# A change to a kernel

A Trainium2 kernel in Tile for eight cores. Each change is traced through the code before it is run; then its result is given, and at the end why.

## The inputs

From the reference program:

~~~python
kernel_name = 'mk_seq_postln_d1_jaxref_r4_c0cd9e'
~~~

The reference program's inputs, by name, type and shape, before any split over the cores:

~~~text
L0_attn_x: bfloat16 [8, 512, 256]
L0_attn_w_qkv: bfloat16 [768, 256]
L0_attn_w_proj: bfloat16 [256, 256]
L0_attn_q_norm_w: bfloat16 [16]
L0_attn_k_norm_w: bfloat16 [16]
L0_ffn_norm_weight: bfloat16 [256]
L0_ffn_router_w: bfloat16 [8, 256]
L0_ffn_sw1: bfloat16 [256, 1024]
L0_ffn_sb1: bfloat16 [1024]
L0_ffn_sw2: bfloat16 [1024, 256]
L0_ffn_sb2: bfloat16 [256]
L0_ffn_ew1: bfloat16 [8, 256, 1024]
L0_ffn_eb1: bfloat16 [8, 1024]
L0_ffn_ew2: bfloat16 [8, 1024, 256]
L0_ffn_eb2: bfloat16 [8, 256]
~~~

## The kernel

This version passes the check below.

~~~python
import ml_dtypes
import numpy as np
from concourse import mybir, bass
from concourse.libnrt import PhysicalAddress, get_dma_mask_from_physical, logical_to_physical_core_id
BF = mybir.dt.bfloat16
F32 = mybir.dt.float32
U32 = mybir.dt.uint32
I32 = mybir.dt.int32
ENGINES = [mybir.EngineType.PE, mybir.EngineType.Activation, mybir.EngineType.DVE, mybir.EngineType.Pool]
ACT = mybir.ActivationFunctionType
ALU = mybir.AluOpType
AX = mybir.AxisListType
T = 512
D = 256
NH = 16
HD = 16
H = 1024
E = 8
NT = 4
C = 96
NC = E * C // 128
SAFE = 10.0
def input_shard_spec():
    return {"L0_attn_x": (("core_a", "core_b", "hbm"), None, None)}
def _consts():
    eye = np.eye(128)
    perm = np.zeros((128, 128))
    for f in range(128):
        i = f % 16
        if i < 8:
            perm[f + 8, f] = 1.0
        else:
            perm[f - 8, f] = 1.0
    p = np.arange(128)
    bones = (p[:, None] // 16 == p[None, :] // 16).astype(np.float64)
    upper = np.triu(np.ones((128, 128)), k=1)
    ones = np.ones((128, 128))
    sel = np.zeros((128, 256))
    for f in range(128):
        sel[f % 16, f] = 1.0
        sel[(f + 8) % 16, 128 + f] = 1.0
    iota = np.broadcast_to(np.arange(1, C + 1), (128, C))
    cb = np.concatenate([eye, perm, bones, upper, ones, sel, iota], axis=1)
    freqs = 32.0 ** (-np.arange(0, HD, 2, dtype=np.float64) / HD)
    ang = freqs[(p % 16) % 8][:, None] * np.arange(T)[None, :]
    cs = np.concatenate([np.cos(ang), np.sin(ang) * np.where(p % 16 < 8, -1.0, 1.0)[:, None]], axis=1)
    small = np.zeros((128, 16))
    small[:, 0] = 1e-6
    small[:, 1] = 1e-5
    small[:, 2] = 1e-13
    small[:, 3] = np.where((p // 16) % 2 == 0, 0.0, -30000.0)
    small[:, 4] = np.where((p // 16) % 2 == 1, 0.0, -30000.0)
    small[:, 5:7] = small[:, 3:5] / -30000.0
    small[:, 8:16] = np.arange(8)[None, :]
    cf = np.concatenate([small, eye], axis=1)
    bf = ml_dtypes.bfloat16
    return cb.astype(bf), cs.astype(bf), np.ascontiguousarray(cf.astype(np.float32))
def kernel(tc, ins, outs):
    nc = tc.nc
    cb, cs, cf = _consts()
    cb_d = nc.inline_tensor(cb, name="const_b")
    cs_d = nc.inline_tensor(cs, name="const_cs")
    cf_d = nc.inline_tensor(cf, name="const_f")
    with tc.sbuf_pool(name="cst", bufs=1) as cst, tc.sbuf_pool(name="wk", bufs=2) as wk, tc.sbuf_pool(name="pp", bufs=4) as pp, tc.sbuf_pool(name="hp", bufs=8) as hp:
        body(nc, tc, ins, outs[0], (cb_d, cs_d, cf_d), cst, wk, pp, hp)
def drain(g):
    for _ in g:
        pass
def wait(n):
    for _ in range(n):
        yield
def body(nc, tc, ins, out, consts, cst, wk, pp, hp):
    pid = nc.sync.partition_id()
    nc.scalar.preload_act_table_set("natural_log_exp_and_others")
    cb = cst.tile([128, 896 + C], BF, name="cb")
    cs = cst.tile([128, 2, T], BF, name="cs")
    wrow = cst.tile([1, 2, HD], BF, name="wrow")
    cf = cst.tile([128, 144], F32, name="cf")
    x_sb = cst.tile([128, NT, D], BF, name="x_sb")
    wqkv = cst.tile([128, 6, D], BF, name="wqkv")
    wproj = cst.tile([128, 2, D], BF, name="wproj")
    wcol = cst.tile([16, 2], BF, name="wcol")
    nwb = cst.tile([128, D], BF, name="nwb")
    nc.scalar.dma_start(out=wqkv[:], in_=ins["L0_attn_w_qkv"].rearrange("(n p) d -> p n d", p=128))
    nc.sync.dma_start(out=cb[:, 0:256], in_=consts[0][:, 0:256])
    nc.sync.dma_start(out=x_sb[:], in_=ins["L0_attn_x"][0].rearrange("(n p) d -> p n d", p=128))
    nc.sync.dma_start(out=cb[:, 256:896 + C], in_=consts[0][:, 256:896 + C])
    nc.sync.dma_start(out=cf[:], in_=consts[2][:])
    nc.sync.dma_start(out=wcol[:, 0:1], in_=ins["L0_attn_q_norm_w"][:].unsqueeze(1))
    nc.sync.dma_start(out=wcol[:, 1:2], in_=ins["L0_attn_k_norm_w"][:].unsqueeze(1))
    nc.sync.dma_start(out=wrow[:, 0, :], in_=ins["L0_attn_q_norm_w"][:].unsqueeze(0))
    nc.sync.dma_start(out=wrow[:, 1, :], in_=ins["L0_attn_k_norm_w"][:].unsqueeze(0))
    nc.sync.dma_start(out=cs[:].rearrange("p a t -> p (a t)"), in_=consts[1][:])
    nc.sync.dma_start(out=wproj[:], in_=ins["L0_attn_w_proj"].rearrange("(n p) d -> p n d", p=128))
    nc.sync.dma_start(out=nwb[:], in_=ins["L0_ffn_norm_weight"][:].unsqueeze(0).broadcast_to([128, D]))
    rw = cst.tile([E, D], BF, name="rw")
    nc.sync.dma_start(out=rw[:], in_=ins["L0_ffn_router_w"][:, :])
    bias1 = cst.tile([72, 128], BF, name="bias1")
    nc.sync.dma_start(out=bias1[0:64, :], in_=ins["L0_ffn_eb1"].rearrange("e (b p) -> (e b) p", p=128))
    nc.sync.dma_start(out=bias1[64:72, :], in_=ins["L0_ffn_sb1"].rearrange("(b p) -> b p", p=128))
    b2 = cst.tile([E + 1, D], BF, name="b2")
    nc.sync.dma_start(out=b2[0:E, :], in_=ins["L0_ffn_eb2"][:, :])
    nc.sync.dma_start(out=b2[E:E + 1, :], in_=ins["L0_ffn_sb2"][:].unsqueeze(0))
    w1a = cst.tile([128, E + 1, 2, H], BF, name="w1a")
    w2a = cst.tile([128, E + 1, 8, D], BF, name="w2a")
    w1 = [w1a[:, e] for e in range(E + 1)]
    w2 = [w2a[:, e] for e in range(E + 1)]
    for e in [E] + list(range(E)):
        s2 = ins["L0_ffn_sw2"] if e == E else ins["L0_ffn_ew2"][e]
        nc.sync.dma_start(out=w2[e], in_=s2.rearrange("(k p) h -> p k h", p=128))
    for e in [E] + list(range(E)):
        s1 = ins["L0_ffn_sw1"] if e == E else ins["L0_ffn_ew1"][e]
        nc.sync.dma_start(out=w1[e], in_=s1.rearrange("(k p) h -> p k h", p=128))
    ident = cb[:, 0:128]
    perm = cb[:, 128:256]
    bones = cb[:, 256:384]
    upper = cb[:, 384:512]
    ones = cb[:, 512:640]
    iotac = cb[:, 896:896 + C]
    iota8 = cf[:, 8:16]
    ident32 = cf[:, 16:144]
    eps_qk = cf[:, 0:1]
    eps_ln = cf[:, 1:2]
    eps2 = cf[:, 1:3]
    warm = cst.tile([128, 512], BF, name="warm")
    nc.vector.memset(warm[:], 1.0)
    zero = cst.tile([128, 128], BF, name="zero")
    nc.vector.memset(zero[:], 0.0)
    vaug = cst.tile([128, NT, NH, 17], BF, name="vaug")
    nc.gpsimd.memset(vaug[:, :, :, 16:17], 1.0)
    comb = cst.tile([128, NT, E + 1], BF, name="comb")
    nc.gpsimd.memset(comb[:, :, E:E + 1], 1.0)
    xT = cst.tile([128, 2, T], BF, name="xT")
    wT = cst.tile([128, 2, 8, 128], BF, name="wT")
    wvT = cst.tile([128, 2, D], BF, name="wvT")
    wpT = cst.tile([128, 2, D], BF, name="wpT")
    qP = [cst.tile([128, 2, T], BF, name=f"qP{i}") for i in range(2)]
    kP = [cst.tile([128, 2, T], BF, name=f"kP{i}") for i in range(2)]
    rwT = cst.tile([128, 2, E], F32, name="rwT")
    b1T = cst.tile([128, 72], F32, name="b1T")
    nb1T = cst.tile([128, 72], F32, name="nb1T")
    bsel = cst.tile([128, E + 1, 8 * (E + 1) + 1], BF, name="bsel")
    nc.gpsimd.memset(bsel[:], 0.0)
    b2c = cst.tile([128, D], BF, name="b2c")
    nc.gpsimd.memset(b2c[:], 0.0)
    hT = cst.tile([128, 2, T], BF, name="hT")
    hn = cst.tile([128, NT, D], BF, name="hn")
    x1 = cst.tile([128, NT, D], F32, name="x1")
    rr1 = cst.tile([128, NT, 2], F32, name="rr1")
    mv = cst.tile([128, NT, 2], F32, name="mv")
    M = cst.tile([128, NT, E], BF, name="M")
    ps1 = cst.tile([128, NT, E], BF, name="ps1")
    Dm = 2 * [cst.tile([128, E * C], BF, name=f"Dm{t}") for t in range(2)]
    DT = 2 * [cst.tile([128, NC, 128], BF, name=f"DT{t}") for t in range(2)]
    cT = cst.tile([128, T], BF, name="cT")
    nc.gpsimd.memset(cT[:], 0.0)
    hS = cst.tile([128, 8, T], BF, name="hS")
    xg = [cst.tile([128, 2, E, C], BF, name=f"xg{i}") for i in range(2)]
    eo = [cst.tile([128, NC, D], BF, name=f"eo{i}") for i in range(2)]
    mine = [cst.tile([128, D], BF, name=f"mine{t}") for t in range(NT)]
    every = [cst.tile([128, 8, D], BF, name=f"every{t}") for t in range(NT)]
    with tc.psum_pool(name="psG", bufs=2) as psG, tc.psum_pool(name="psF", bufs=1) as psF:
        def gtile(shape, dt):
            return psG.tile(shape, dt, name="g")
        pools = {"f": psF, "e": psF}
        nf = [0]
        def ftile(shape, dt=F32, fixed=False):
            nf[0] += not fixed
            if pools["f"] is psF and 0 in routed and 1 not in live and nf[0] % 2:
                return gtile(shape, dt)
            if pools["f"] is psF or nf[0] % 3 == 0:
                return psF.tile(shape, dt, name="f")
            return pools["f"].tile(shape, dt, name="f")
        def etile(shape, dt=F32):
            return pools["e"].tile(shape, dt, name="f" if pools["e"] is psF else "e")
        po_now = []
        idle = []
        done = object()
        def dummy(n=1):
            for _ in range(n):
                if idle:
                    nc.tensor.matmul(idle[0][:], lhsT=zero[:, 0:E + 1], rhs=warm[:, 0:D], start=False, stop=False)
                else:
                    nc.tensor.matmul(po_now[0][:, 272:512], lhsT=ident, rhs=warm[:, 0:240], start=True, stop=True)
        left = [0]
        def filler(n, corr=True):
            for _ in range(n):
                if corr and left[0] > 1:
                    next(fill)
                else:
                    dummy()
        def front(psS):
            p = gtile([128, 512], F32)
            for i in range(6):
                nc.tensor.matmul(p[:], lhsT=warm[:, 0:128], rhs=warm[:], start=True, stop=True)
            ws = psS.tile([128, 2, 2, 4, 128], BF, name="s")
            order = (0, 2, 1, 3)
            for half in range(2):
                for k in range(2):
                    for c in range(2):
                        n = order[2 * half + c]
                        src = wqkv[:, n, k * 128:(k + 1) * 128]
                        nc.tensor.transpose(ws[:, half, k, 2 * c, :], src, ident)
                        nc.tensor.matmul(ws[:, half, k, 2 * c + 1, :], lhsT=src, rhs=perm, is_transpose=True, start=True, stop=True)
                if half == 0:
                    nc.vector.tensor_copy(wT[:, :, 0:4, :], ws[:, 0])
                    for k in range(2):
                        p = (gtile if k else ftile)([128, T], BF)
                        for t in range(NT):
                            nc.tensor.transpose(p[:, t * 128:(t + 1) * 128], x_sb[:, t, k * 128:(k + 1) * 128], ident)
                        (nc.vector.tensor_copy if k else nc.scalar.copy)(xT[:, k, :], p[:])
                else:
                    nc.scalar.copy(wT[:, :, 4:8, :], ws[:, 1])
            p = gtile([128, 2, 2], F32)
            nc.tensor.matmul(p[:, 0, :], lhsT=cb[0:16, 640:768], rhs=wcol[:], start=True, stop=True)
            nc.tensor.matmul(p[:, 1, :], lhsT=cb[0:16, 768:896], rhs=wcol[:], start=True, stop=True)
            wf = cst.tile([128, 2, 2], F32, name="wf")
            nc.vector.tensor_copy(wf[:], p[:])
            dst = [(qP, 0, 0), (kP, 0, 1), (qP, 1, 0), (kP, 1, 1)]
            def vpart():
                p = gtile([128, 2, D], BF)
                for k in range(2):
                    for n in range(2):
                        nc.tensor.transpose(p[:, k, n * 128:(n + 1) * 128], wqkv[:, 4 + n, k * 128:(k + 1) * 128], ident)
                nc.vector.tensor_copy(wvT[:], p[:])
            def project(c):
                s = psS.tile([128, 2, 512], F32, name="s")
                for r in range(2):
                    for k in range(2):
                        nc.tensor.matmul(s[:, r, :], lhsT=wT[:, k, 2 * c + r, :], rhs=xT[:, k, :], start=(k == 0), stop=(k == 1))
                sq = wk.tile([128, 512], BF, name="sq")
                nc.scalar.activation(sq[:], s[:, 0, :], ACT.Square)
                return s, sq
            def values(t):
                pv = gtile([128, D], F32)
                for k in range(2):
                    nc.tensor.matmul(pv[:], lhsT=xT[:, k, t * 128:(t + 1) * 128], rhs=wvT[:, k, :], start=(k == 0), stop=(k == 1))
                nc.vector.tensor_copy(vaug[:, t, :, 0:16], pv[:].rearrange("p (h d) -> p h d", d=HD))
            def terms(c, s):
                wi = dst[c][2]
                ts = []
                for r in range(2):
                    ts.append(wk.tile([128, 512], BF, name=f"t{r + 1}", bufs=3))
                    nc.vector.scalar_tensor_tensor(ts[r][:], s[:, r, :], wf[:, r, wi:wi + 1], cs[:, r, :], ALU.mult, ALU.mult)
                return ts
            def rms(c, sq):
                pss = ftile([128, 512])
                nc.tensor.matmul(pss[:], lhsT=bones, rhs=sq[:], start=True, stop=True)
                ln = wk.tile([128, 512], F32, name="ln", bufs=1)
                nc.scalar.activation(ln[:], pss[:], ACT.Ln, bias=eps_qk, scale=1.0 / HD)
                rs = wk.tile([128, 2, 512], BF, name="rs", bufs=3)
                if dst[c][0] is kP:
                    nc.scalar.activation(rs[:, 0, :], ln[:], ACT.Exp, scale=-0.5)
                    return [rs[:, 0, :]] * 2
                for par in range(2):
                    nc.scalar.activation(rs[:, par, :], ln[:], ACT.Exp, bias=cf[:, 3 + par:4 + par], scale=-0.5)
                return [rs[:, par, :] for par in range(2)]
            def rotate(c, ts, rs):
                outp, oc, _ = dst[c]
                spare = nc.gpsimd if c < 3 else nc.vector
                (nc.gpsimd if c < 2 else nc.vector).tensor_tensor(ts[0][:], ts[0][:], ts[1][:], ALU.add)
                nc.vector.tensor_tensor(outp[0][:, oc, :], ts[0][:], rs[0], ALU.mult)
                spare.tensor_tensor(outp[1][:, oc, :], ts[0][:], rs[1], ALU.mult)
            s, sq = project(0)
            ts = terms(0, s)
            vpart()
            for c in range(4):
                if c < 3:
                    s, sq_next = project(c + 1)
                filler(3 if c == 3 else 1, False)
                rs = rms(c, sq)
                if c < 3:
                    ts_next = terms(c + 1, s)
                rotate(c, ts, rs)
                filler(3 if c == 3 else 1, False)
                values(c)
                if c == 0:
                    bias_weights()
                if c == 1:
                    unsafe.append(scores_unsafe())
                filler(12 if c == 3 else 0, False)
                if c < 3:
                    ts, sq = ts_next, sq_next
        def scores_unsafe():
            w2m = wk.tile([1, 2, HD], F32, name="w2m", bufs=1)
            nc.vector.tensor_tensor(w2m[:], wrow[:], wrow[:], ALU.mult)
            top = wk.tile([1, 2], F32, name="top", bufs=1)
            nc.vector.tensor_reduce(out=top[:], in_=w2m[:], axis=AX.X, op=ALU.max)
            flag = cst.tile([1, 1], I32, name="flag_s")
            nc.vector.tensor_tensor(top[:, 0:1], top[:, 0:1], top[:, 1:2], ALU.mult)
            nc.vector.tensor_scalar(flag[:], top[:, 0:1], SAFE * SAFE, None, ALU.is_gt)
            return nc.values_load(flag[0:1, 0:1], engines=ENGINES, min_val=0, max_val=1)
        def subtract_max(psS):
            for par in range(2):
                nc.vector.tensor_scalar(kP[par][:], kP[par][:], cf[:, 6 - par:7 - par], cf[:, 5 + par:6 + par], ALU.mult, ALU.add)
                for c in range(2):
                    z = wk.tile([128, NT, 128], BF, name="t1", bufs=3)
                    nc.vector.memset(z[:], 0.0)
                    for qt in range(NT):
                        n = (qt + 1) * 128
                        for j in range(4):
                            s = psS.tile([128, 2, 512], F32, name="s")
                            nc.tensor.matmul(s[:, 0, 0:n], lhsT=qP[par][32 * j:32 * j + 32, c, n - 128:n], rhs=kP[par][32 * j:32 * j + 32, c, 0:n],
                                             start=True, stop=True, tile_position=(32 * j, 0))
                            L = wk.tile([128, 512], F32, name="ln", bufs=1)
                            nc.scalar.copy(L[:, 0:n], s[:, 0, 0:n])
                            nc.gpsimd.affine_select(L[:, n - 128:n], L[:, n - 128:n], pattern=[[-1, 128]], compare_op=ALU.is_ge, fill=-1e30, base=0, channel_multiplier=1)
                            mx = wk.tile([128, 1], F32, name="mx")
                            nc.vector.tensor_reduce(out=mx[:], in_=L[:, 0:n], axis=AX.X, op=ALU.max)
                            f = 32 * j + 16 * (1 - par)
                            nc.vector.tensor_scalar(z[:, qt, f:f + 1], mx[:], -1.0, None, ALU.mult)
                    p = gtile([128, NT, 128], BF)
                    for qt in range(NT):
                        nc.tensor.transpose(p[:, qt, :], z[:, qt, :], ident)
                    nc.vector.tensor_tensor(qP[par][:, c, :], p[:].rearrange("p a b -> p (a b)"), qP[par][:, c, :], ALU.add)
        def bias_weights():
            p = gtile([128, 2 * E + 72], BF)
            for k in range(2):
                nc.tensor.transpose(p[:, k * E:(k + 1) * E], rw[:, k * 128:(k + 1) * 128], ident[0:E, 0:E])
            nc.tensor.transpose(p[:, 2 * E:2 * E + 72], bias1[:], ident[0:72, 0:72])
            nc.vector.tensor_copy(b1T[:], p[:, 2 * E:2 * E + 72])
            nc.vector.tensor_scalar(rwT[:].rearrange("p k e -> p (k e)"), p[:, 0:2 * E], -1.0, None, ALU.mult)
            nc.gpsimd.tensor_copy(bsel[:, :, 0:8 * (E + 1):E + 1], b1T[:].rearrange("p (e b) -> p e b", b=8))
            nc.gpsimd.tensor_scalar(nb1T[:], b1T[:], -1.0, None, ALU.mult)
        def proj_weights():
            p = gtile([128, 2, D], BF)
            for k in range(2):
                for n in range(2):
                    nc.tensor.transpose(p[:, k, n * 128:(n + 1) * 128], wproj[:, n, k * 128:(k + 1) * 128], ident)
            nc.vector.tensor_copy(wpT[:], p[:])
        ats = {}
        po_of = {}
        def steps_of(qt):
            nb = qt + 1
            if nb == 1:
                return [[[8 * c + 2 * j + par for c in range(2) for par in range(2)] for j in (j0, j0 + 2)] for j0 in range(2)]
            if nb == 2:
                return [[[8 * c + 2 * j + par for par in range(2)] for j in (j0, j0 + 2)] for c in range(2) for j0 in range(2)]
            return [[[8 * c + 2 * j + par] for j in (j0, j0 + 2)] for c in range(2) for j0 in range(2) for par in range(2)]
        def scores(qt, heads):
            qs = slice(qt * 128, (qt + 1) * 128)
            nb = qt + 1
            npk = len(heads[0])
            s = psS.tile([128, 2, 512], F32, name="s")
            P = pp.tile([128, 2, 4, 128], BF, name="P")
            for gi in range(npk):
                for kb in range(nb):
                    for bank in range(2):
                        i, c = heads[bank][gi] % 8, heads[bank][gi] // 8
                        j, par = i // 2, i % 2
                        b = gi * nb + kb
                        nc.tensor.matmul(s[:, bank, b * 128:(b + 1) * 128], lhsT=kP[par][32 * j:32 * j + 32, c, kb * 128:(kb + 1) * 128],
                                         rhs=qP[par][32 * j:32 * j + 32, c, qs], start=True, stop=True)
            w = npk * nb
            nc.scalar.activation(P[:, :, 0:w, :], s[:, :, 0:w * 128].rearrange("p a (b q) -> p a b q", q=128), ACT.Exp, scale=0.25)
            blk = P[:, :, qt:w:nb, :] if npk > 1 else P[:, :, qt, :]
            nc.gpsimd.affine_select(blk, blk, pattern=[[0, 2], [0, npk], [1, 128]] if npk > 1 else [[0, 2], [1, 128]], compare_op=ALU.is_ge, fill=0.0, base=0, channel_multiplier=-1)
            return P
        def pv(qt, heads, P, last):
            nb = qt + 1
            if qt not in po_of:
                po_of[qt] = po_now[0] = psO.tile([128, 512], F32, name="po")
            po = po_of[qt][:, 0:272].rearrange("p (h d) -> p h d", d=17)
            for bank in range(2):
                for gi, h in enumerate(heads[bank]):
                    for kb in range(nb):
                        nc.tensor.matmul(po[:, h, :], lhsT=P[:, bank, gi * nb + kb, :], rhs=vaug[:, kb, h, :], start=(kb == 0), stop=(kb == nb - 1))
            if last:
                with tc.high_priority():
                    rden = wk.tile([128, NH], F32, name="rden")
                    nc.vector.reciprocal(rden[:], po[:, :, 16])
                    at = wk.tile([128, NH, HD], BF, name="at")
                    nc.vector.tensor_tensor(at[:], po[:, :, 0:16], rden[:].unsqueeze(2).broadcast_to([128, NH, HD]), ALU.mult)
                ats[qt] = at
        def post(g, gaps):
            t0 = 2 * g
            tt = slice(t0, t0 + 2)
            ps = slice(g * 256, (g + 1) * 256)
            yield from wait(gaps[0])
            pt = gtile([128, 2, 2, 128], BF)
            for t in range(2):
                atf = ats[t0 + t][:].rearrange("p h d -> p (h d)")
                for k in range(2):
                    nc.tensor.transpose(pt[:, k, t, :], atf[:, k * 128:(k + 1) * 128], ident)
            aT = wk.tile([128, 2, 2, 128], BF, name="aT", bufs=1)
            (nc.scalar.copy if g else nc.vector.tensor_copy)(aT[:], pt[:])
            yield from wait(gaps[1])
            py = gtile([128, 2, D], F32)
            for t in range(2):
                for k in range(2):
                    nc.tensor.matmul(py[:, t, :], lhsT=aT[:, k, t, :], rhs=wpT[:, k, :], start=(k == 0), stop=(k == 1))
            y = x1[:, tt, :]
            nc.vector.tensor_tensor(y, py[:], x_sb[:, tt, :], ALU.add)
            st = wk.tile([128, 2, 6], F32, name="st")
            for t in range(2):
                nc.vector.bn_stats(st[:, t, :], y[:, t, :])
            for t in range(2):
                nc.vector.bn_aggr(mv[:, t0 + t, :], st[:, t, :])
            ve = wk.tile([128, 2, 2], F32, name="ve")
            nc.vector.tensor_tensor(ve[:], eps2.unsqueeze(1).broadcast_to([128, 2, 2]), mv[:, tt, 1:2].broadcast_to([128, 2, 2]), ALU.add)
            nc.scalar.activation(ve[:], ve[:], ACT.Ln)
            nc.scalar.activation(rr1[:, tt, :], ve[:], ACT.Exp, scale=-0.5)
            hf = wk.tile([128, 2, D], F32, name="hf", bufs=1)
            for t in range(2):
                nc.vector.scalar_tensor_tensor(hf[:, t, :], y[:, t, :], mv[:, t0 + t, 0:1], nwb[:], ALU.subtract, ALU.mult)
            yield from wait(gaps[2])
            pt = gtile([128, 2, 2, 128], F32)
            for t in range(2):
                for k in range(2):
                    nc.tensor.transpose(pt[:, k, t, :], hf[:, t, k * 128:(k + 1) * 128], ident32)
            h32 = wk.tile([128, 2, 2, 128], F32, name="h32", bufs=1)
            (nc.scalar.copy if g else nc.vector.tensor_copy)(h32[:], pt[:])
            for t in range(2):
                nc.vector.tensor_scalar(hn[:, t0 + t, :], hf[:, t, :], rr1[:, t0 + t, 1:2], None, ALU.mult)
            yield from wait(gaps[3])
            hot.append(g)
            pl = gtile([128, 2, E], F32)
            for t in range(2):
                for k in range(2):
                    nc.tensor.matmul(pl[:, t, :], lhsT=h32[:, k, t, :], rhs=rwT[:, k, :], start=(k == 0), stop=(k == 1))
                    if k == 1:
                        if g == 0:
                            filler(3)
                        else:
                            next(main)
            pr = wk.tile([128, 2, E], F32, name="pr", bufs=1)
            for t in range(2):
                nc.scalar.activation(pr[:, t, :], pl[:, t, :], ACT.Exp, scale=rr1[:, t0 + t, 1:2])
            nc.vector.tensor_scalar(pr[:], pr[:], 1.0, None, ALU.add)
            nc.vector.reciprocal(pr[:], pr[:])
            m8 = wk.tile([128, 2, 8], F32, name="m8")
            i8 = wk.tile([128, 2, 8], U32, name="i8")
            for t in range(2):
                nc.vector.max(m8[:, t, :], pr[:, t, :])
            for t in range(2):
                nc.vector.max_index(i8[:, t, :], m8[:, t, :], pr[:, t, :])
            fi = wk.tile([128, 2, 2], F32, name="fi")
            nc.vector.tensor_copy(fi[:], i8[:, :, 0:2])
            oh = wk.tile([128, 2, 2, E], BF, name="oh", bufs=1)
            nc.vector.tensor_tensor(oh[:], iota8.unsqueeze(1).unsqueeze(1).broadcast_to([128, 2, 2, E]), fi[:].unsqueeze(3).broadcast_to([128, 2, 2, E]), ALU.is_equal)
            nc.vector.tensor_tensor(M[:, tt, :], oh[:, :, 0, :], oh[:, :, 1, :], ALU.add)
            pt = gtile([128, 2, 2, 128], BF)
            for t in range(2):
                for k in range(2):
                    nc.tensor.transpose(pt[:, k, t, :], hn[:, t0 + t, k * 128:(k + 1) * 128], ident)
            nc.scalar.copy(hT[:, :, ps], pt[:].rearrange("p k t q -> p k (t q)"))
            yield from wait(gaps[4])
            yield "routed"
            pc = gtile([128, 2, E], F32)
            nc.tensor.matmul(pc[:, 0, :], lhsT=upper, rhs=M[:, t0, :], start=True, stop=True)
            nc.tensor.matmul(pc[:, 1, :], lhsT=ones, rhs=M[:, t0, :], start=True, stop=False)
            nc.tensor.matmul(pc[:, 1, :], lhsT=upper, rhs=M[:, t0 + 1, :], start=False, stop=True)
            nc.vector.scalar_tensor_tensor(ps1[:, tt, :], pc[:], 1.0, M[:, tt, :], ALU.add, ALU.mult)
            place(g)
            sm = wk.tile([128, 2, 1], F32, name="sm")
            nc.vector.scalar_tensor_tensor(sm[:], m8[:, :, 0:1], 1e-6, m8[:, :, 1:2], ALU.add, ALU.add)
            nc.vector.reciprocal(sm[:], sm[:])
            nc.vector.tensor_tensor(pr[:], pr[:], sm[:].broadcast_to([128, 2, E]), ALU.mult)
            nc.vector.tensor_tensor(comb[:, tt, 0:E], M[:, tt, :], pr[:], ALU.mult)
        def place(g):
            for t in (2 * g, 2 * g + 1):
                with tc.high_priority():
                    nc.vector.tensor_tensor(Dm[t][:].rearrange("p (e c) -> p e c", c=C), iotac.unsqueeze(1).broadcast_to([128, E, C]),
                                            ps1[:, t, :].unsqueeze(2).broadcast_to([128, E, C]), ALU.is_equal)
        Dw = [cst.tile([128, E * C], BF, name=f"Dw{t}") for t in range(2)]
        def weigh(g):
            for t in range(2):
                nc.gpsimd.tensor_tensor(Dw[t][:].rearrange("p (e c) -> p e c", c=C), Dm[2 * g + t][:].rearrange("p (e c) -> p e c", c=C),
                                        comb[:, 2 * g + t, 0:E].unsqueeze(2).broadcast_to([128, E, C]), ALU.mult)
        def residual(g):
            for t in (2 * g, 2 * g + 1):
                nc.gpsimd.tensor_scalar(x1[:, t, :], x1[:, t, :], mv[:, t, 0:1], rr1[:, t, 0:1], ALU.subtract, ALU.mult)
        def slot_major(g):
            p = gtile([E + 1, 256], BF)
            for t in range(2):
                nc.tensor.transpose(p[:, t * 128:(t + 1) * 128], comb[:, 2 * g + t, :], ident)
            nc.scalar.copy(cT[0:E + 1, g * 256:(g + 1) * 256], p[:])
            for t in range(2):
                pt = gtile([128, NC, 128], BF)
                for i in range(NC):
                    nc.tensor.transpose(pt[:, i, :], Dw[t][:, i * 128:(i + 1) * 128], ident)
                (nc.scalar.copy if t else nc.vector.tensor_copy)(DT[2 * g + t][:], pt[:])
                yield
        def relu_bias(o, p, b, n):
            with tc.high_priority():
                nc.vector.tensor_tensor(o, p, nb1T[:, b:b + n].unsqueeze(2).broadcast_to([128, n, p.shape[2]]), ALU.max)
        def relu(o, p, b, n):
            for i in range(n):
                with tc.high_priority():
                    nc.scalar.activation(o[:, i, :], p[:, i, :], ACT.Relu, bias=b1T[:, b + i:b + i + 1])
        HS, HE = 0, 3
        def correction():
            p = ftile([E + 1, D], fixed=True)
            flat = bsel[:].rearrange("p e x -> p (e x)")
            for i, (e, hb) in enumerate(todo):
                o = e * (8 * (E + 1)) + hb * (E + 1)
                nc.tensor.matmul(p[:], lhsT=flat[:, o:o + E + 1], rhs=w2[e][:, hb, :], start=(i == 0), stop=(i == len(todo) - 1))
                if i == 0:
                    idle.append(p)
                left[0] -= 1
                if i == len(todo) - 1:
                    idle.clear()
                yield
            nc.vector.tensor_tensor(b2c[0:E + 1, :], p[:], b2[:], ALU.add)
        def shared(g):
            ps = slice(g * 256, (g + 1) * 256)
            for h0 in range(0, 8, 2):
                p = ftile([128, 2, 256])
                for hb in (h0, h0 + 1):
                    for k in range(2):
                        nc.tensor.matmul(p[:, hb - h0, :], lhsT=w1[E][:, k, hb * 128:(hb + 1) * 128], rhs=hT[:, k, ps], start=(k == 0), stop=(k == 1))
                (relu_bias if h0 >= HS else relu)(hS[:, h0:h0 + 2, ps], p, 64 + h0, 2)
                yield
        def dispatch(g):
            for o, n in ((0, 512), (512, 256)):
                for k in range(2):
                    p = ftile([128, n])
                    for t in (2 * g, 2 * g + 1):
                        nc.tensor.matmul(p[:], lhsT=hn[:, t, k * 128:(k + 1) * 128], rhs=Dm[t][:, o:o + n], start=(t % 2 == 0), stop=(t % 2 == 1))
                    with tc.high_priority():
                        (nc.vector.tensor_copy if o or g == 0 else nc.scalar.copy)(xg[g][:, k].rearrange("p e c -> p (e c)")[:, o:o + n], p[:])
                    yield
        hid = {}
        def fc1(g, e):
            hid[g, e] = hp.tile([128, 8, C], BF, name="hid")
            for h0, h1 in ((0, HE), (HE, 8)):
                p = ftile([128, h1 - h0, C])
                for hb in range(h0, h1):
                    for k in range(2):
                        nc.tensor.matmul(p[:, hb - h0, :], lhsT=w1[e][:, k, hb * 128:(hb + 1) * 128], rhs=xg[g][:, k, e, :], start=(k == 0), stop=(k == 1))
                (relu_bias if h0 else relu)(hid[g, e][:, h0:h1, :], p, e * 8 + h0, h1 - h0)
                yield
        def fc2(g, q):
            sets = [((1, 32, 64, 0, 0), (2, 0, 64, 0, 64)), ((0, 0, 64, 0, 0), (3, 32, 64, 1, 64)),
                    ((0, 64, 32, 0, 64), (1, 0, 32, 0, 96), (2, 64, 32, 1, 0), (3, 0, 32, 1, 32))]
            for si, pieces in enumerate(sets):
                if si < 2:
                    p = etile([128, 1 + si, D])
                for hb in range(8):
                    for j, c0, n, i, pp0 in pieces:
                        nc.tensor.matmul(p[pp0:pp0 + n, i, :], lhsT=hid[g, 4 * q + j][:, hb, c0:c0 + n], rhs=w2[4 * q + j][:, hb, :], start=(hb == 0), stop=(hb == 7))
                with tc.high_priority():
                    if si == 0:
                        nc.vector.tensor_copy(eo[g][:, 3 * q + 1, :], p[:, 0, :])
                    elif si == 2:
                        nc.scalar.copy(eo[g][:, 3 * q:3 * q + 3:2, :], p[:])
                if si != 1:
                    yield
        yt = {}
        def shared2(g):
            yt[g] = [pools["y"].tile([128, D], F32, name="y") for _ in range(2)]
            for t in range(2):
                qs = slice((2 * g + t) * 128, (2 * g + t + 1) * 128)
                for hb in range(8):
                    nc.tensor.matmul(yt[g][t][:], lhsT=hS[:, hb, qs], rhs=w2[E][:, hb, :], start=(hb == 0), stop=False)
                    if hb % 2:
                        yield
        def combine(g):
            for t in (2 * g, 2 * g + 1):
                qs = slice(t * 128, (t + 1) * 128)
                p = yt[g][t - 2 * g][:]
                nc.tensor.matmul(p, lhsT=cT[:, qs], rhs=b2c[:], start=False, stop=False)
                for i in (1, 4, 0, 2, 3, 5)[:NC]:
                    nc.tensor.matmul(p, lhsT=DT[t][:, i, :], rhs=eo[g][:, i, :], start=False, stop=(i == NC - 1))
                finish(t, p)
                yield
        def finish(t, p, norm=True):
            y = x1[:, t, :]
            nc.vector.tensor_tensor(y, p, y, ALU.add)
            if not norm:
                return
            st = wk.tile([128, 6], F32, name="st2")
            nc.vector.bn_stats(st[:], y)
            m2 = wk.tile([128, 2], F32, name="m2")
            nc.vector.bn_aggr(m2[:], st[:])
            rr = wk.tile([128, 2], F32, name="rr2")
            nc.scalar.activation(rr[:, 0:1], m2[:, 1:2], ACT.Ln, bias=eps_ln)
            nc.scalar.activation(rr[:, 1:2], rr[:, 0:1], ACT.Exp, scale=-0.5)
            nc.vector.tensor_scalar(mine[t][:], y, m2[:, 0:1], rr[:, 1:2], ALU.subtract, ALU.mult)
        def overflowed():
            p = gtile([1, 2, E], F32)
            for g in range(2):
                for t in range(2):
                    nc.tensor.matmul(p[:, g, :], lhsT=ones[:, 0:1], rhs=M[:, 2 * g + t, :], start=(t == 0), stop=(t == 1))
            most = wk.tile([1, 1], F32, name="most", bufs=1)
            nc.vector.tensor_reduce(out=most[:], in_=p[:].rearrange("p g e -> p (g e)"), axis=AX.X, op=ALU.max)
            flag = cst.tile([1, 1], I32, name="flag_o")
            nc.vector.tensor_scalar(flag[:], most[:], float(C), None, ALU.is_gt)
            return flag
        def overflow():
            og = wk.tile([128, NT, E], BF, name="og", bufs=1)
            nc.vector.tensor_scalar(og[:], ps1[:], float(C), None, ALU.is_gt)
            nc.vector.tensor_tensor(og[:], og[:], comb[:, :, 0:E], ALU.mult)
            p = gtile([E, T], BF)
            for t in range(NT):
                nc.tensor.transpose(p[:, t * 128:(t + 1) * 128], og[:, t, :], ident)
            nc.vector.tensor_copy(cT[0:E, :], p[:])
            Y = [etile([128, T]), psF.tile([128, T], F32, name="f")]
            for d in range(2):
                nc.tensor.matmul(Y[d][:], lhsT=zero[:], rhs=warm[:], start=True, stop=False)
            with tc.For_i(0, E, 1) as e:
                p = gtile([128, T], F32)
                nc.tensor.matmul(p[:], lhsT=ident[0:E, bass.ds(e, 1)].broadcast_to([E, 128]), rhs=cT[0:E, :], start=True, stop=True)
                gate = wk.tile([128, T], BF, name="t2", bufs=3)
                nc.vector.tensor_copy(gate[:], p[:])
                for hb in range(8):
                    p = pools["f"].tile([128, T], F32, name="f")
                    for k in range(2):
                        nc.tensor.matmul(p[:], lhsT=w1a[:, bass.ds(e, 1), k, hb * 128:(hb + 1) * 128], rhs=hT[:, k, :], start=(k == 0), stop=(k == 1))
                    h = wk.tile([128, T], BF, name="t1", bufs=3)
                    if hb < HE:
                        nc.scalar.activation(h[:], p[:], ACT.Relu, bias=b1T[:, bass.ds(e * 8 + hb, 1)])
                        nc.vector.tensor_tensor(h[:], h[:], gate[:], ALU.mult)
                    else:
                        nc.vector.scalar_tensor_tensor(h[:], p[:], nb1T[:, bass.ds(e * 8 + hb, 1)], gate[:], ALU.max, ALU.mult)
                    for d in range(2):
                        nc.tensor.matmul(Y[d][:], lhsT=w2a[:, bass.ds(e, 1), hb, d * 128:(d + 1) * 128], rhs=h[:], start=False, stop=False)
            for d in range(2):
                nc.tensor.matmul(Y[d][:], lhsT=zero[:], rhs=warm[:], start=False, stop=True)
            for g in range(2):
                o = wk.tile([128, 2, 256], F32, name="hf", bufs=1)
                for d in range(2):
                    nc.vector.tensor_copy(o[:, d, :], Y[d][:, g * 256:(g + 1) * 256])
                for t in range(2):
                    p = gtile([128, D], F32)
                    for d in range(2):
                        nc.tensor.transpose(p[:, d * 128:(d + 1) * 128], o[:, d, t * 128:(t + 1) * 128], ident32)
                    finish(2 * g + t, p[:], g == 0)
        def branch(flag, f):
            pe_order.pop().__exit__(None, None, None)
            with tc.If(flag > 0):
                f()
            ordered()
        pe_order = []
        def ordered():
            pe_order.append(tc.manual_schedule(engines={mybir.EngineType.PE, mybir.EngineType.Pool}))
            pe_order[0].__enter__()
        def chain(*gs):
            for i in gs:
                yield from i
        def weave(a, na, b, nb):
            live = [(a, na), (b, nb)]
            while live:
                for x in list(live):
                    for _ in range(x[1]):
                        if next(x[0], done) is done:
                            live.remove(x)
                            break
                        yield
        def experts1(g, es):
            return chain(*[fc1(g, e) for e in es])
        def both():
            weigh(0)
            residual(0)
            yield from weave(experts1(0, range(1, 4)), 1, shared2(0), 1)
            yield from weave(experts1(0, range(4, 8)), 3, fc2(0, 0), 1)
            while 1 not in routed:
                yield
            sets = fc2(0, 1)
            yield next(sets)
            head = shared(1)
            for _ in range(3):
                yield next(head)
            yield from slot_major(0)
            yield from sets
            while live:
                yield
            yield from head
            yield from combine(0)
            yield from dispatch(1)
            weigh(1)
            residual(1)
            branch(nc.values_load(over[0][0:1, 0:1], engines=ENGINES + [mybir.EngineType.SP], min_val=0, max_val=1), overflow)
            yield from shared2(1)
            yield from experts1(1, range(4))
            yield from weave(experts1(1, range(4, 8)), 3, fc2(1, 0), 1)
            yield from weave(fc2(1, 1), 1, slot_major(1), 1)
            yield from combine(1)
        def by_two(gen):
            for _ in gen:
                next(gen, None)
                yield
        fa = chain(shared(0), dispatch(0), by_two(experts1(0, range(1))))
        posts = [post(0, (1, 1, 2, 1, 2)), post(1, (2, 3, 10, 3, 6))]
        routed = set()
        over = []
        hot = []
        live = []
        def advance():
            for g in list(live):
                r = next(posts[g], done)
                if r == "routed":
                    routed.add(g)
                    if g == 0:
                        dummy(6)
                        drain(fill)
                elif r is done:
                    live.remove(g)
                    if g == 1:
                        over.append(overflowed())
        def slot():
            advance()
            if 0 in routed:
                next(fa, None)
            else:
                filler(4 if live else 3)
        ordered()
        todo = [(e, hb) for e in [E] + list(range(E)) for hb in range(HS if e == E else HE, 8)]
        left[0] = len(todo)
        fill = correction()
        with tc.psum_pool(name="psS", bufs=2) as psS, tc.psum_pool(name="psO", bufs=1) as psO:
            po_now.append(psO.tile([128, 512], F32, name="po"))
            po_of[0] = po_now[0]
            unsafe = []
            front(psS)
            branch(unsafe[0], lambda: subtract_max(psS))
            steps = [(qt, h) for qt in range(NT) for h in steps_of(qt)]
            pend = []
            def flush():
                qt, h, P = pend.pop(0)
                last = h == steps_of(qt)[-1]
                pv(qt, h, P, last)
                if last and qt % 2:
                    live.append(qt // 2)
            for n, (qt, h) in enumerate(steps):
                pend.append((qt, h, scores(qt, h)))
                if n == 1:
                    proj_weights()
                if len(pend) > 2:
                    flush()
                if n > 1:
                    slot()
                else:
                    dummy(4)
            while pend:
                flush()
                slot()
        with tc.psum_pool(name="psF2", bufs=2) as psF2, tc.psum_pool(name="psE", bufs=1) as psE, tc.psum_pool(name="psY", bufs=2) as psY:
            pools["f"], pools["e"], pools["y"] = psF2, psE, psY
            main = chain(fa, both())
            while next(main, done) is not done:
                advance()
            pe_order.pop().__exit__(None, None, None)
            with tc.collective(replica_groups=[list(range(8))], shared_outs=[v[:] for v in every], sems=NT) as cc:
                for arm in tc.SwitchCoreId([mybir.EngineType.Pool], n=256):
                    node = arm.node_id_4
                    r = arm.logical % 8
                    base = arm.logical - r
                    phys = [logical_to_physical_core_id(base + i, node, trn_type="TRN2") for i in range(8)]
                    root = PhysicalAddress.from_phys(phys[0], node_id=node)
                    for t in range(NT):
                        cc.remote_dma(every[t][:, r, :], mine[t][:], remote_sem=cc.sems[t], pid=root.pnc, routing_id=root.rid,
                                      dma_engine_mask=get_dma_mask_from_physical(phys[r], phys[0]))
                    if r == 0:
                        tot = sum(bin(get_dma_mask_from_physical(q, phys[0])).count("1") for q in phys)
                        for t in range(NT):
                            cc.wait_inc(cc.sems[t], tot, acquire=[every[t][:]])
            for t in range(NT):
                with tc.If(pid < 1):
                    nc.sync.dma_start(out=out[:, t * 128:(t + 1) * 128, :].rearrange("r p d -> p r d"), in_=every[t][:])
~~~

## The check

Each version is built for the chip and then run in the instruction-level simulator with its race detector on. The run must end, and the outputs must be finite and agree with the reference within bounds. A version can fail by a data race, a semaphore race, a deadlock, NaN or inf, wrong values, a read of memory that it has not written, or a refusal by the build. The simulator fills memory that was never written with NaN and refuses most reads of bytes that still belong to an earlier tile. Tile gives a tile its slot at its first write; tiles of one tag take their slots in the order in which the code first writes them, while other ready work may be reordered; a deadlock over slots is found when the kernel is built.

## Change 1, to the kernel above

~~~diff
--- before.py
+++ after.py
@@ -398,8 +398,7 @@
                 nc.vector.bn_aggr(mv[:, t0 + t, :], st[:, t, :])
             ve = wk.tile([128, 2, 2], F32, name="ve")
             nc.vector.tensor_tensor(ve[:], eps2.unsqueeze(1).broadcast_to([128, 2, 2]), mv[:, tt, 1:2].broadcast_to([128, 2, 2]), ALU.add)
-            nc.scalar.activation(ve[:], ve[:], ACT.Ln)
-            nc.scalar.activation(rr1[:, tt, :], ve[:], ACT.Exp, scale=-0.5)
+            nc.gpsimd.tensor_scalar(rr1[:, tt, :], ve[:], -0.5, None, ALU.pow)
             hf = wk.tile([128, 2, D], F32, name="hf", bufs=1)
             for t in range(2):
                 nc.vector.scalar_tensor_tensor(hf[:, t, :], y[:, t, :], mv[:, t0 + t, 0:1], nwb[:], ALU.subtract, ALU.mult)
@@ -573,10 +572,9 @@
             nc.vector.bn_stats(st[:], y)
             m2 = wk.tile([128, 2], F32, name="m2")
             nc.vector.bn_aggr(m2[:], st[:])
-            rr = wk.tile([128, 2], F32, name="rr2")
-            nc.scalar.activation(rr[:, 0:1], m2[:, 1:2], ACT.Ln, bias=eps_ln)
-            nc.scalar.activation(rr[:, 1:2], rr[:, 0:1], ACT.Exp, scale=-0.5)
-            nc.vector.tensor_scalar(mine[t][:], y, m2[:, 0:1], rr[:, 1:2], ALU.subtract, ALU.mult)
+            rr = wk.tile([128, 1], F32, name="rr2")
+            nc.gpsimd.tensor_scalar(rr[:], m2[:, 1:2], 1e-5, -0.5, ALU.add, ALU.pow)
+            nc.vector.tensor_scalar(mine[t][:], y, m2[:, 0:1], rr[:], ALU.subtract, ALU.mult)
         def overflowed():
             p = gtile([1, 2, E], F32)
             for g in range(2):
~~~

### Trace

1. Hunks in order.
   - Hunk 1, `post`: two ACT instructions, Ln in place on `ve` and Exp into `rr1[:, tt, :]`, become one Pool `tensor_scalar` with `ALU.pow`. It reads `ve` [128,2,2] F32 and writes `rr1` [128,2,2].
   - Hunk 2, `finish`: `rr` (tag `rr2`, pool `wk`, 2 slots) shrinks from [128,2] to [128,1]. ACT Ln and Exp become one Pool `tensor_scalar` (add, then pow) reading `m2[:, 1:2]`. The `mine[t]` line reads `rr[:]` instead of `rr[:, 1:2]`.
   - No PSUM bank, explicit semaphore or yield changes.

2. Is the arithmetic of hunk 1 the same? Before, it was exp(-0.5·ln(ve)), which is ve^-0.5. Now it is ve pow -0.5, with the scalar as the exponent. `ve` is `eps2` plus variance: column 0 has 1e-5 and column 1 has 1e-13, from `small[:, 1]` and `small[:, 2]`. Both are positive, since a variance is not negative. At t0=0, `rr1[:, 0:2, :]` is filled; at g=1, `rr1[:, 2:4, :]`. Every later read falls in those columns: `rr1[:, t0 + t, 1:2]` in `hn` and the router Exp, and `rr1[:, t, 0:1]` in `residual`. Values agree.

3. Arithmetic of hunk 2: the old bias was `eps_ln`, which is `cf[:, 1:2]` = 1e-5. The new immediate is 1e-5, added before the pow. Column 1 of `m2` is the variance, as in the Ln it replaces. `rr[:]` is then the full [128,1] scalar and is written entirely before `mine[t]` reads it. No unwritten column remains.

4. Are the operands legal on Pool? `ve`, `rr1`, `m2` and `rr` come from `wk` or `cst`, both SBUF pools, so the ban on GpSimd touching PSUM is not met. All are F32 with ordinary partition dim 0 of 128. Whether `ALU.pow` exists on Pool is the open point: the Trainium skill does not say. It is an elementwise `tensor_scalar`, an instruction that Pool already runs in `residual`; that shows the form, not the operator. No printed line refuses it. Some build risk stays.

5. Can the Pool order deadlock? `ordered()` fixes PE and Pool in code order. In `post`, the pow waits for DVE's `ve`, which waits for `bn_aggr`, `x1` and the `py` matmuls, all emitted earlier. The next Pool `affine_select` waits behind it, delaying `P` and later `pv` matmuls. The `py` matmuls precede those on PE and need only `aT`, from an `at` that an earlier `pv` completed. Every edge points backward in code, so no cycle forms.

6. Slots: `ve` has 2 slots and two calls, g=0 and g=1. `m2` and `rr2` also have 2 slots: finish(0) and finish(1) fill them, and finish(2) waits for the Pool read of `m2` and DVE read of `rr` from finish(0). Both readers depend only on finish(0). This closes on the tiles' releases.

7. Middle trip: `combine(0)` emits pow(t=0), pow(t=1), then `weigh(1)` on Pool. PE goes on with `dispatch(1)` and needs no `rr`. `weigh(1)` needs `Dm` and `comb` from `post(1)`, which has left `live` by `while live: yield`. No reverse dependency appears.

8. Does the conditional path hold? `overflow` now places Pool work in the If through `finish(2 * g + t, p[:], g == 0)`. The flag is loaded with `engines=ENGINES + [mybir.EngineType.SP]`, and `ENGINES` contains `Pool`. Pool therefore has the condition. `branch` leaves the manual schedule before the If and re-enters after it.

9. Ordering of data: Pool writes `rr1`, then DVE and ACT read it. Pool itself reads it in `residual`. The Trainium skill warns that successive Pool instructions are no barrier between Q7 cores. Here each partition reads its own value, and Tile tracks the tile dependencies and emits the waits. `mine[t]` is written by DVE and read by `remote_dma`, unchanged.

10. Table and accuracy: removing Ln and Exp leaves the other Ln and Exp users under the same preloaded set. The scale for routing is one positive factor per token, so small differences do not reorder experts.

11. The riskiest new access is the pow on Pool feeding `hn` and `mine`. Order is closed by the backward code edges and tile dependencies, values by the epsilon constants. The remaining doubt is the operator's legality on Pool. The forecast is a pass, with a build refusal as the main alternative.

Verdict before the run: it passes the check (chance of passing: 84 in 100).

### Result

The version was refused by the build.

~~~text
AssertionError: tensor_scalar on nc.gpsimd: op0=pow and op1=bypass must each be one of bypass, add, subtract, mult, max, min, is_equal, is_gt, is_ge, is_le, is_lt, the Pool engine's TENSOR_SCALAR op set (neuron-cc: NCC_IXCG966 "Instruction engine check failed (Pool)"; a bit-vector op pair is a Vector-engine-only form there, NCC_IBIR766). not_equal and the bit-vector ops run on nc.vector.tensor_scalar; divide, pow, mod and abs_max on neither engine's tensor_scalar
~~~

## Trying a fix

Step 4 leaves pow on Pool open; the message settles it. The build names op0=pow and op1=bypass on nc.gpsimd, which matches hunk 1's line in post: its scalars are -0.5 and None. Pool's TENSOR_SCALAR set holds arithmetic add, subtract, mult, max, min and comparisons, and pow is on neither engine's tensor_scalar, so moving the line to nc.vector would not cure it. Hunk 2's line in finish has the same slip as op1, after add, and would be refused next. A repair that keeps both sites off ACT has to supply v^-0.5 from admitted operators. Newton's step o*(1.5-0.5*v*o*o) needs only mult and add on Pool; the seed 2/(1+v) needs one reciprocal on nc.vector and never exceeds v^-0.5. One helper serves both places.

~~~diff
--- before.py
+++ after.py
@@ -373,4 +373,13 @@
                     nc.vector.tensor_tensor(at[:], po[:, :, 0:16], rden[:].unsqueeze(2).broadcast_to([128, NH, HD]), ALU.mult)
                 ats[qt] = at
+        def rsqrt(o, v, shape):
+            s = wk.tile(shape, F32, name="nr")
+            nc.gpsimd.tensor_scalar(s[:], v, 0.5, 0.5, ALU.mult, ALU.add)
+            nc.vector.reciprocal(o, s[:])
+            for _ in range(16):
+                nc.gpsimd.tensor_tensor(s[:], o, o, ALU.mult)
+                nc.gpsimd.tensor_tensor(s[:], s[:], v, ALU.mult)
+                nc.gpsimd.tensor_scalar(s[:], s[:], -0.5, 1.5, ALU.mult, ALU.add)
+                nc.gpsimd.tensor_tensor(o, o, s[:], ALU.mult)
         def post(g, gaps):
             t0 = 2 * g
@@ -399,5 +408,5 @@
             ve = wk.tile([128, 2, 2], F32, name="ve")
             nc.vector.tensor_tensor(ve[:], eps2.unsqueeze(1).broadcast_to([128, 2, 2]), mv[:, tt, 1:2].broadcast_to([128, 2, 2]), ALU.add)
-            nc.gpsimd.tensor_scalar(rr1[:, tt, :], ve[:], -0.5, None, ALU.pow)
+            rsqrt(rr1[:, tt, :], ve[:], [128, 2, 2])
             hf = wk.tile([128, 2, D], F32, name="hf", bufs=1)
             for t in range(2):
@@ -574,5 +583,6 @@
             nc.vector.bn_aggr(m2[:], st[:])
             rr = wk.tile([128, 1], F32, name="rr2")
-            nc.gpsimd.tensor_scalar(rr[:], m2[:, 1:2], 1e-5, -0.5, ALU.add, ALU.pow)
+            nc.gpsimd.tensor_scalar(m2[:, 1:2], m2[:, 1:2], 1e-5, None, ALU.add)
+            rsqrt(rr[:], m2[:, 1:2], [128, 1])
             nc.vector.tensor_scalar(mine[t][:], y, m2[:, 0:1], rr[:], ALU.subtract, ALU.mult)
         def overflowed():
~~~

Both pow uses are gone, and every new Pool operator is in the printed set. From 2/(1+v) the iteration rises towards v^-0.5; sixteen rounds suffice for v between about 1e-5 and 1e5. The new tag nr adds two small slots, and its edges point backward in code. The remaining risks are a variance outside that range, the longer Pool chain, or an unforeseen limit in the build. A pass is likely. Chance of passing: 87 in 100.

The patched version passed the check.

The run confirms that the operators now used pass the build and that the values stay in bounds; the patched version was not run on a chip. The patch cures the fault for the check and keeps both sites off ACT. It gives up the single Pool instruction: `rsqrt` issues 65 on Pool and one DVE reciprocal, and `finish` adds one more. Neither site was tested alone, and the stated range of `v` was not tested at its ends.

## Why change 1 failed

A `tensor_scalar` on `nc.gpsimd` is legal only when both of its operators belong to Pool's own set; the rule comes from the build's message. Before the change, `post` and `finish` formed the inverse square root on ACT with Ln and Exp, so no `tensor_scalar` carried the power. Values, slots and ordering played no part in the refusal.

On a chip. The build refuses this version, so no program exists and nothing reaches a chip.

The trace in hindsight. Step 4 went wrong. It posed the right question, "Whether `ALU.pow` exists on Pool is the open point", and admitted that `residual` shows only the form, yet leaned to a pass. "No printed line refuses it" took the absence of a refusal for permission. Step 11 carried the doubt along, named a build refusal as the main alternative and still forecast a pass.

The printed code gave a hint, though not the operator table. The Pool `tensor_scalar` calls of the passing kernel use only `ALU.subtract` and `ALU.mult`, and pow appears nowhere in it on any engine.

Steps 2 and 3 are right as algebra, but such a match says nothing of legality. Neither they nor step 4 examined the two operator pairs separately. The same algebra written with mult, add and a DVE reciprocal passed in the patched version, placed at the same two points of the code.

Two slips had no bearing on the refusal. Step 5 said that the `py` matmuls need only `aT`, but they also read `wpT`. Step 6 left out the two normed `finish` calls in `overflow`, whose `m2` and `rr2` tiles come in code order between those of `finish(1)` and `finish(2)` in `combine`.

To carry over. When a change moves arithmetic to `nc.gpsimd.tensor_scalar`, check each of its two operators against the Pool engine's operator set. Another `tensor_scalar` already running on Pool with different operators does not vouch for a new one such as pow.
